# A change to a kernel

A Trainium2 kernel in raw Bass. Each change is traced through the code before it is run; then its result is given, and at the end why.

## The inputs

From the reference program:

~~~python
kernel_name = 'mk_decoder_preln_d1_seqx_r4_5aa9d0'
~~~

The reference program's inputs, by name, type and shape:

~~~text
x: float32 [8, 100, 256]
ctx_1024: float32 [8, 361, 256]
L0_attn_Wq: float32 [256, 256]
L0_attn_bq: float32 [256]
L0_attn_Wk: float32 [256, 256]
L0_attn_bk: float32 [256]
L0_attn_Wv: float32 [256, 256]
L0_attn_bv: float32 [256]
L0_attn_Wo: float32 [256, 256]
L0_attn_bo: float32 [256]
L0_attn_token_positions: int32 [512]
L0_xattn_W: float32 [256, 256]
L0_xattn_b: float32 [256]
L0_ffn_Wg: float32 [256, 8]
L0_ffn_W1: float32 [8, 256, 512]
L0_ffn_W2: float32 [8, 512, 256]
~~~

## The kernel

This version passes the check below. Parts that the changes do not touch are left out, as marked.

~~~python
import concourse.bass as bass
from concourse import mybir
from concourse.alu_op_type import AluOpType as ALU
from contextlib import ExitStack
B, S, D = 8, 100, 256
H, DK = 16, 16
M = 361
E, F = 8, 512
KC = D // 128
FC = F // 128
MC = [128, 128, M - 256]
# ... lines 12 to 17 stand in the diff
NT = (B * S + E * (SLOT - 1)) // SLOT
NL = (B * S + SLOT - 1) // SLOT
R16 = 0
RA, RB = 64, 72
RSP = 80
# ... lines 23 to 30 stand in the diff
    with stack:
        def sb(name, shape, dt=fp32):
            return stack.enter_context(nc.sbuf_tensor(name, shape, dt))
        def pb(name, shape):
            return stack.enter_context(nc.psum_tensor(name, shape, fp32))
        def sem(name):
            return stack.enter_context(nc.semaphore(name))
        xs = sb("xs", [S, B, D])
        wqkv = sb("wqkv", [128, KC, 3 * D])
        wo = sb("wo", [128, KC, D])
        rope_sb = sb("rope_sb", [S, 2, QKW])
        bias = sb("bias", [S, 4 * D])
        wx = sb("wx", [128, KC, D])
        bx = sb("bx", [128, KC])
        wg_sb = sb("wg_sb", [128, KC, E])
        w1_sb = sb("w1_sb", [128, E, KC, F])
        w2_sb = sb("w2_sb", [128, E, FC, D])
# ... lines 48 to 60 stand in the diff
        mx = sb("mx", [128, KC, D])
        wb = sb("wb", [128, KC])
        zero = sb("zero", [SLOT, D])
# ... lines 64 to 73 left out
        z = sb("z", [S, D])
        zT = sb("zT", [128, KC, S])
        t1 = sb("t1", [S, QKW])
# ... lines 77 to 89 stand in the diff
        gT = sb("gT", [128, KC, S])
        cq = sb("cq", [S, 1])
        mx1 = sb("mx1", [S, 1])
# ... lines 93 to 139 left out
        mine = sb("mine", [S, E, B])
        posf = sb("posf", [S, B])
        pos = sb("pos", [S, B], mybir.dt.int32)
# ... lines 143 to 149 stand in the diff
        xg = []
        for i in range(2):
            xg.append(old_ctx[:, taken:taken + D])
# ... lines 153 to 158 left out
        x_sorted = nc.dram_tensor("x_sorted", (NT * SLOT, D), fp32)[:]
        y_sorted = nc.dram_tensor("y_sorted", (NT * SLOT, D), fp32)[:]
        scores = pb("scores", [128, 4, 512])
# ... lines 162 to 167 stand in the diff
                                                     ("stats_made", "mv_made", "veps_made", "rstd_made"))
        z_ready, zT_made, zT_kept = sem("z_ready"), sem("zT_made"), sem("zT_kept")
# ... lines 170 to 178 stand in the diff
        z2_ready, z2T_made, z2T_kept = sem("z2_ready"), sem("z2T_made"), sem("z2T_kept")
        g_made, g_kept, c_kept = sem("g_made"), sem("g_kept"), sem("c_kept")
        a_made, mx_step, nb_ready = sem("a_made"), sem("mx_step"), sem("nb_ready")
        p2_ready, p2T_made, p2T_kept = sem("p2_ready"), sem("p2T_made"), sem("p2T_kept")
        r2_made, al_made, x2_ready = sem("r2_made"), sem("al_made"), sem("x2_ready")
        z3_ready, z3T_made, z3T_kept = sem("z3_ready"), sem("z3T_made"), sem("z3T_kept")
        z3_stored = sem("z3_stored")
        lg_made, lg_kept = sem("lg_made"), sem("lg_kept")
        route_step, lge_ready = sem("route_step"), sem("lge_ready")
        probT_made, half_made, top_made, thr_made, room_made, sel_made = (
            sem(n) for n in ("probT_made", "half_made", "top_made", "thr_made", "room_made", "sel_made"))
        to_probT, to_half, to_top, to_thr, to_room, to_sel = (
            sem(n) for n in ("prob_ready", "probT_kept", "top_ready", "thr8_ready", "counts_ready", "sel_ready"))
        hot_ready, ranks_made, pos_ready, eid_ready = (
            sem(n) for n in ("hot_ready", "ranks_made", "pos_ready", "eid_ready"))
        zeroed, scattered = sem("zeroed"), sem("scattered")
        xg_loaded = [sem(f"xg_loaded{i}") for i in range(2)]
        xT_made, xT_kept, h_made, h_kept = sem("xT_made"), sem("xT_kept"), sem("h_made"), sem("h_kept")
        hT_made, hT_kept, f_made, f_kept = sem("hT_made"), sem("hT_kept"), sem("f_made"), sem("f_kept")
        y_stored, gathered, out_ready = sem("y_stored"), [sem(f"gathered{b}") for b in range(B)], sem("out_ready")
        waited = sem("waited")
        out_done = sem("out_done")
        def pipeline(eng, last_lag, body):
            def at(i):
                return lambda lag: (i - lag) if 0 <= i - lag < B else None
            for i in range(last_lag + 1):
                body(at(i))
            with eng.Fori(last_lag + 1, B) as i:
                body(lambda lag: i - lag if lag else i)
            for i in range(B, B + last_lag):
                body(at(i))
# ... lines 210 to 219 left out
        def at_least(eng, s, value, most=None):
            if isinstance(value, int):
                if most is not None:
                    value = min(value, most)
                if value <= 0:
                    return
            eng.wait_ge(s, value)
        def inverse_deviation(pool, k, b, done):
            pool.wait_ge(mv_made[k], b + 1)
            nc.gpsimd.tensor_add(veps[k][:], mv[k][:, 1:2], eps[:]).then_inc(veps_made[k], 1)
            pool.wait_ge(veps_made[k], b + 1)
            at_least(pool, done, b)
# ... lines 232 to 237 stand in the diff
            sp.dma_start(xs[:, 0, :], x[0]).then_inc(ld["x0"], 16)
            sp.dma_start(idf[:], ident).then_inc(ld["ident"], 16)
# ... lines 240 to 247 stand in the diff
            sp.dma_start(bx[:], b_x).then_inc(ld["wx"], 16)
            sp.dma_start(wg_sb[:], wg).then_inc(ld["wx"], 16)
            sp.dma_start(ctxT[:], ctx_t).then_inc(ld["ctx"], 16)
            for c in range(3):
                sp.dma_start(ctxN[0:MC[c], :, c, :], ctx_n[:, 128 * c:128 * c + MC[c]].rearrange("b p d -> p b d")
                             ).then_inc(ld["ctx"], 16)
            sp.dma_start(rc[:], router_const).then_inc(ld["rc"], 16)
            sp.dma_start(tie[:], tie_order.partition_broadcast(S)).then_inc(ld["rc"], 16)
            sp.dma_start(w1_sb[:].rearrange("p e k f -> p (e k) f"), w1).then_inc(ld["w1"], 16)
# ... lines 257 to 263 stand in the diff
            def load(t, k):
                at_least(sp, xT_made, t - 1)
                sp.dma_start(xg[k][:], x_sorted[bass.ds(t * SLOT, SLOT), :]).then_inc(xg_loaded[k], 16)
            load(0, 0)
            load(1, 1)
            with sp.Fori(2, NT - 1, 2) as t:
                for k in range(2):
                    load(t + k, k)
                    sp.wait_ge(f_kept, t + k - 1)
                    sp.dma_start(y_sorted[bass.ds((t + k - 2) * SLOT, SLOT), :], ya[:, t + k - 2, :]
                                 ).then_inc(y_stored, 16)
            for t in range(NT - 2, NT):
                sp.wait_ge(f_kept, t + 1)
                sp.dma_start(y_sorted[t * SLOT:(t + 1) * SLOT, :], ya[:, t, :]).then_inc(y_stored, 16)
            for b in range(B):
                sp.wait_ge(out_ready, b + 1)
                sp.dma_start(out[b], xs[:, b, :]).then_inc(out_done, 16)
            sp.wait_ge(out_done, 16 * B)
# ... lines 282 to 284 left out
        def _(pool):
            nc.gpsimd.memset(eps[:], EPS).then_inc(pool_set, 1)
# ... lines 287 to 293 stand in the diff
            pool.wait_ge(ld["bias"], 16)
            pool.wait_ge(ld["rope"], 16)
            nc.gpsimd.tensor_mul(rb[:], bias[:, 0:QKW], rope_sb[:, 0])
            for j in range(2):
                last = nc.gpsimd.tensor_mul(swapped(rb2[:])[:, :, j], swapped(bias[:, 0:QKW])[:, :, 1 - j],
# ... lines 299 to 303 left out
            def body(on):
                b = on(0)
                if b is not None and not first(b):
# ... lines 307 to 323 stand in the diff
                if b is not None:
                    inverse_deviation(pool, 2, b, z3_ready)
# ... lines 326 to 329 left out
                if b is not None:
                    pool.wait_ge(z3_ready, b + 1)
                    nc.gpsimd.tensor_copy(z3a[:, b, :], z3[:]).then_inc(z3_stored, 1)
# ... lines 333 to 336 left out
            for b in range(B):
                nc.gpsimd.indirect_dma_start(x_sorted, bass.IndirectOffsetOnAxis(pos[:, b:b + 1], 0),
                                             z3a[:, b, :], None).then_inc(scattered, 16)
            pool.wait_ge(y_stored, 16 * NT)
            for b in range(B):
                nc.gpsimd.indirect_dma_start(yg[:, b, :], None, y_sorted,
                                             bass.IndirectOffsetOnAxis(pos[:, b:b + 1], 0)).then_inc(gathered[b], 16)
        @block.scalar
# ... lines 345 to 384 stand in the diff
            def body(on):
                b = on(1)
                if b is not None:
                    act.wait_ge(z2T_made, b + 1)
                    at_least(act, g_made, b)
                    nc.scalar.copy(zT[:].rearrange("p c s -> p (c s)"), bank[0][:, 0:KC * S]).then_inc(z2T_kept, 1)
                b = on(2)
                if b is not None:
                    act.wait_ge(p2T_made, b + 1)
                    at_least(act, al_made, b)
                    nc.scalar.copy(p2T[:, 0:2].rearrange("p c s -> p (c s)"), bank[3][:, 0:2 * S]
                                   ).then_inc(p2T_kept, 1)
                    nc.scalar.copy(p2T[0:MC[2], 2], bank[3][0:MC[2], 2 * S:3 * S]).then_inc(p2T_kept, 1)
                b = on(1)
                if b is not None:
                    act.wait_ge(g_made, b + 1)
                    at_least(act, a_made, b)
                    for c in range(KC):
                        nc.scalar.activation(gT[:, c], bank[1][:, c * S:(c + 1) * S], ACT.Identity,
                                             bias=wb[:, c:c + 1]).then_inc(g_kept, 1)
                b = on(3)
                if b is not None:
                    act.wait_ge(z3T_made, b + 1)
                    at_least(act, lg_made, b)
                    nc.scalar.copy(z3c[:].rearrange("p c s -> p (c s)"), bank[5][:, 0:KC * S]).then_inc(z3T_kept, 1)
                b = on(1)
                if b is not None:
# ... lines 412 to 414 left out
                    nc.scalar.activation(p2[:], bank[2][0:S, 0:M], ACT.Exp, bias=nb[:],
# ... lines 416 to 418 left out
            nc.scalar.activation(lge[:], lgm[:], ACT.Exp).then_inc(lge_ready, 1)
            def step(i):
# ... lines 421 to 425 left out
                if b is not None:
                    act.wait_ge(f_made, b + 1)
                    nc.scalar.copy(ya[:, b, :], bank[3][:, 0:D]).then_inc(f_kept, 1)
            tile_pipeline(act, step)
        @block.vector
        def _(dve):
            def statistics(k, b, done):
                if first(b):
                    dve.wait_ge(ld["x0"], 16)
                else:
                    dve.wait_ge(ld["x"], 16)
                dve.sem_inc(waited, 1)
                nc.vector.bn_stats(stats[k][:], xs[:, b, :]).then_inc(stats_made[k], 1)
# ... lines 439 to 442 left out
            def normalised(k, b, zb, done, reader):
                dve.wait_ge(rstd_made[k], b + 1)
# ... lines 445 to 455 stand in the diff
                    dve.wait_ge(qk_made, b + 1)
                    at_least(dve, qk_step, b)
                    q = bank[6][0:S, 0:QKW]
                    nc.vector.tensor_tensor(t1[:], q, rope_sb[:, 0], ALU.mult)
                    for j in range(2):
# ... lines 461 to 503 stand in the diff
                nc.vector.tensor_copy(mx[:, c], bank[c][:, 0:D])
                nc.vector.tensor_copy(wb[:, c:c + 1], bank[c][:, D:D + 1])
            nc.vector.tensor_copy(bb[:], bank[0][0:S, D + 1:D + 2]).then_inc(m_kept, 1)
            def body(on):
                b = on(2)
                if b is not None:
                    dve.wait_ge(p2_ready, b + 1)
                    nc.vector.reciprocal(r2[:], l2[:]).then_inc(r2_made, 1)
                    dve.wait_ge(r2_made, b + 1)
                    dve.wait_ge(al_made, b + 1)
                    nc.vector.scalar_tensor_tensor(xs[:, b, :], bank[4][0:S, 0:D], r2[:], xs[:, b, :],
                                                   ALU.mult, ALU.add).then_inc(x2_ready, 1)
# ... lines 516 to 518 left out
                if b is not None:
                    dve.wait_ge(x1_ready, b + 1)
                    statistics(1, b, z2_ready)
                b = on(2)
                if b is not None:
                    normalised(2, b, z3, z3_ready, z3T_made)
                b = on(1)
                if b is not None:
# ... lines 527 to 529 left out
                    nc.vector.tensor_tensor(cq[:], bank[1][0:S, 2 * S:2 * S + 1], bb[:], ALU.add).then_inc(c_kept, 1)
                    dve.wait_ge(a_made, b + 1)
                    nc.vector.tensor_reduce(mx1[:], bank[2][0:S, 0:M], AX.X, ALU.max).then_inc(mx_step, 1)
                    dve.wait_ge(c_kept, b + 1)
                    dve.wait_ge(mx_step, 2 * b + 1)
                    nc.vector.tensor_tensor(mc[:], mx1[:], cq[:], ALU.add).then_inc(mx_step, 1)
                    dve.wait_ge(mx_step, 2 * b + 2)
                    at_least(dve, p2_ready, b)
                    nc.vector.tensor_tensor(nb[:], cq[:], mc[:], ALU.subtract).then_inc(nb_ready, 1)
                b = on(0)
                if b is not None:
                    if first(b):
                        dve.wait_ge(zT_made, B)
                    normalised(1, b, z, z2_ready, z2T_made)
# ... lines 544 to 548 left out
            steps = [0]
            def link(ins):
                steps[0] += 1
                ins.then_inc(route_step, 1)
                dve.wait_ge(route_step, steps[0])
            def over_e(ap):
                return ap.unsqueeze(1).to_broadcast([S, E, B])
# ... lines 556 to 562 left out
            nc.vector.tensor_tensor(prob[:], lge[:].rearrange("p b e -> p e b"), over_e(lrec[:]),
                                    ALU.mult).then_inc(to_probT, 1)
# ... lines 565 to 576 left out
            nc.vector.tensor_reduce(thr8[:], joined[:], AX.X, ALU.min).then_inc(to_thr, 1)
# ... lines 578 to 582 left out
            nc.vector.tensor_tensor_scan(cum[:], ones[:], eq[:], 0.0, ALU.mult, ALU.add).then_inc(to_room, 1)
# ... lines 584 to 590 left out
            link(nc.vector.tensor_reduce(anyone[:], selv.rearrange("p e b -> p b e"), AX.X, ALU.max))
            link(nc.vector.tensor_scalar(free[:], anyone[:], -1.0, 1.0, ALU.mult, ALU.add))
            link(nc.vector.tensor_tensor(selx[:], selv, over_e(free[:]), ALU.max))
            link(nc.vector.tensor_tensor(ps[:], selx[:], prob[:], ALU.mult))
            link(nc.vector.scalar_tensor_tensor(msk[:], selx[:], -1.0, ps[:], ALU.add, ALU.add))
            link(nc.vector.tensor_reduce(best[:], by_b(msk), AX.X, ALU.max))
            link(nc.vector.tensor_tensor(isb[:], msk[:], over_e(best[:]), ALU.is_equal))
            dve.wait_ge(ld["rc"], 64)
            link(nc.vector.tensor_tensor(wt[:], isb[:], tie[:].unsqueeze(2).to_broadcast([S, E, B]), ALU.mult))
            link(nc.vector.tensor_reduce(wmax[:], by_b(wt), AX.X, ALU.max))
# ... lines 601 to 604 left out
            link(nc.vector.tensor_reduce(load_e[:], tot, AX.X, ALU.add))
            link(nc.vector.tensor_tensor(fills[:], load_e[:].unsqueeze(2).to_broadcast([S, E, NL]),
                                         stp[:, 0:NL].unsqueeze(1).to_broadcast([S, E, NL]), ALU.is_gt))
            link(nc.vector.tensor_reduce(tiles_e[:], fills[:], AX.X, ALU.add))
            link(nc.vector.tensor_tensor_scan(end_e[:], one_row[:, 0:E],
                                              tiles_e[:], 0.0, ALU.mult, ALU.add))
            link(nc.vector.tensor_tensor_scan(upto[:].rearrange("p e b -> p (e b)"), one_row[:],
                                              tot.rearrange("p e b -> p (e b)"), 0.0, ALU.mult, ALU.add))
            link(nc.vector.tensor_tensor(past[:], end_e[0:1, :].unsqueeze(1).to_broadcast([1, NT, E]),
                                         stp[0:1, NL:NL + NT].unsqueeze(2).to_broadcast([1, NT, E]), ALU.is_le))
            link(nc.vector.tensor_reduce(eidf[:], past[:], AX.X, ALU.add))
            nc.vector.tensor_scalar(eid[:], eidf[:], float(E - 1), None, ALU.min).then_inc(eid_ready, 1)
            link(nc.vector.tensor_tensor(upto[:], upto[:], tot, ALU.subtract))
            link(nc.vector.tensor_tensor(shift[:], end_e[:], tiles_e[:], ALU.subtract))
            link(nc.vector.scalar_tensor_tensor(shift[:], shift[:], float(SLOT), upto[:, :, 0], ALU.mult, ALU.subtract))
            link(nc.vector.tensor_tensor(place[:], upto[:], count[:, 0], ALU.add))
            link(nc.vector.tensor_tensor(place[:], place[:], shift[:].unsqueeze(2).to_broadcast([S, E, B]), ALU.add))
            link(nc.vector.tensor_tensor(mine[:], place[:], hot[:], ALU.mult))
            link(nc.vector.tensor_reduce(posf[:], by_b(mine), AX.X, ALU.add))
# ... lines 624 to 636 left out
            for b in range(B):
                dve.wait_ge(gathered[b], 16)
                nc.vector.scalar_tensor_tensor(xs[:, b, :], yg[:, b, :], best[:, b:b + 1], xs[:, b, :],
                                               ALU.mult, ALU.add).then_inc(out_ready, 1)
# ... lines 641 to 670 stand in the diff
                    for c in range(KC):
                        last = nc.tensor.transpose(bank[4][:, c * S:(c + 1) * S], o[:, c * 128:(c + 1) * 128],
                                                   idf[0:S, 0:S])
                    last.then_inc(oT_made, 1)
                    if first(b):
# ... lines 676 to 727 stand in the diff
                    heads(0)
                    probs_transposed(2)
                    heads(1)
                    probs_transposed(3)
                    heads(2)
                    heads(3)
# ... lines 734 to 746 stand in the diff
                    mm(bank[c][:, 0:D], wx[:, k, i], wx[:, k, :], start=(k == 0), stop=(k == KC - 1))
                for k in range(KC):
                    mm(bank[c][:, D:D + 1], wx[:, k, i], bx[:, k:k + 1], start=(k == 0), stop=(k == KC - 1))
            for k in range(KC):
                last = mm(bank[0][0:S, D + 1:D + 2], bxw[:, k], bx[:, k:k + 1], start=(k == 0), stop=(k == KC - 1))
            last.then_inc(m_made, 1)
            pe.wait_ge(m_kept, 1)
            pe.wait_ge(ld["ctx"], 64)
            def body(on):
                b = on(1)
                if b is not None:
                    pe.wait_ge(z2_ready, b + 1)
                    at_least(pe, z2T_kept, b)
                    for c in range(KC):
                        last = nc.tensor.transpose(bank[0][:, c * S:(c + 1) * S], z[:, c * 128:(c + 1) * 128],
                                                   idf[0:S, 0:S])
                    last.then_inc(z2T_made, 1)
                b = on(2)
                if b is not None:
                    pe.wait_ge(p2_ready, b + 1)
                    at_least(pe, p2T_kept, 2 * b)
                    for c in range(3):
                        last = nc.tensor.transpose(bank[3][0:MC[c], c * S:(c + 1) * S],
                                                   p2[:, c * 128:c * 128 + MC[c]], idf[0:S, 0:S])
                    last.then_inc(p2T_made, 1)
                b = on(1)
                if b is not None:
# ... lines 774 to 776 left out
                    for j in range(KC):
                        for c in range(KC):
                            mm(bank[1][:, j * S:(j + 1) * S], mx[:, c, 128 * j:128 * j + 128], zT[:, c],
                               start=(c == 0), stop=(c == KC - 1))
                    for c in range(KC):
                        last = mm(bank[1][0:S, 2 * S:2 * S + 1], zT[:, c], wb[:, c:c + 1],
# ... lines 783 to 785 left out
                if b is not None:
                    pe.wait_ge(p2T_kept, 2 * b + 2)
                    at_least(pe, x2_ready, b)
                    for c in range(3):
                        last = mm(bank[4][0:S, 0:D], p2T[0:MC[c], c], ctxN[0:MC[c], b, c, :],
# ... lines 791 to 793 left out
                if b is not None:
                    pe.wait_ge(z3_ready, b + 1)
                    at_least(pe, z3T_kept, b)
                    for c in range(KC):
                        last = nc.tensor.transpose(bank[5][:, c * S:(c + 1) * S], z3[:, c * 128:(c + 1) * 128],
                                                   idf[0:S, 0:S])
# ... lines 800 to 818 left out
            pe.wait_ge(ld["rc"], 64)
# ... lines 820 to 829 left out
            mm(bank[3][0:64, 0:1], rc[0:8, RSP:RSP + 64], thr8[:], start=True, stop=True).then_inc(thr_made, 1)
# ... lines 831 to 835 left out
            nc.tensor.transpose(bank[4][0:S, 0:64], sel[:], idf[0:64, 0:64]).then_inc(sel_made, 1)
# ... lines 837 to 842 left out
            pe.wait_ge(ld["w1"], 16)
            pe.wait_ge(ld["w2"], 16)
            pe.wait_ge(eid_ready, 1)
            def step(i, k):
                a, b = staged(i)
                if a is not None:
# ... lines 849 to 853 left out
                    for c in range(KC):
                        last = nc.tensor.transpose(bank[0][:, c * SLOT:(c + 1) * SLOT],
                                                   xg[k][:, c * 128:(c + 1) * 128], idf[:])
                    last.then_inc(xT_made, 1)
                if b is not None:
                    pe.wait_ge(h_kept, b + 1)
                    at_least(pe, hT_kept, b)
                    for f in range(FC):
                        last = nc.tensor.transpose(bank[2][:, f * SLOT:(f + 1) * SLOT],
                                                   h[:, f * 128:(f + 1) * 128], idf[:])
                    last.then_inc(hT_made, 1)
                if a is not None:
                    e = pe.value_load(eid[0:1, bass.ds(a, 1)], min_val=0, max_val=E - 1)
                    pe.wait_ge(xT_kept, a + 1)
                    for c in range(KC):
                        last = mm(bank[1][:], xT[:, c], w1_sb[:, e, c, :], start=(c == 0), stop=(c == KC - 1))
                    last.then_inc(h_made, 1)
                if b is not None:
# ... lines 872 to 874 left out
                    for f in range(FC):
                        last = mm(bank[3][:, 0:D], hT[:, f], w2_sb[:, e, f, :], start=(f == 0), stop=(f == FC - 1))
# ... lines 877 to 884 left out
def shape_constants():
    import numpy as np
    pos = np.arange(S, dtype=np.float32)[:, None]
    inv = (np.float32(1.0) / np.float32(10000.0) ** (np.arange(0, DK, 2, dtype=np.float32) / np.float32(DK)))
    ang = (pos * inv.astype(np.float32)).astype(np.float32)
    cos = np.repeat(np.cos(ang), 2, axis=1)
    sin = np.repeat(np.sin(ang), 2, axis=1) * np.tile([-1.0, 1.0], DK // 2)
    rope = np.zeros((S, 2, 2, H, DK), np.float32)
# ... lines 893 to 901 stand in the diff
        for b in range(B):
            k = e * B + b
            rc[k, R16 + 16 * (b % 4) + 2 * e + b // 4] = 1
            rc[e, RSP + k] = 1
            rc[k, RTOT + e * B:RTOT + (e + 1) * B] = -1
# ... lines 907 to 913 stand in the diff
            "steps": np.concatenate([SLOT * np.arange(NL), np.arange(NT)]).astype(np.float32)}
def kernel(**inputs):
    import numpy as np
    import concourse.bacc as bacc
    from concourse.bass_utils import run_bass_kernel_spmd
    a = {k: np.asarray(v) for k, v in inputs.items()}
    def chunks(w):
        return w.reshape(-1, 128, w.shape[-1]).transpose(1, 0, 2)
    ctx = a["ctx_1024"]
    data = {
        "x": a["x"],
        "ctx_t": ctx.reshape(B, M, KC, 128).transpose(3, 0, 2, 1),
        "ctx_n": ctx,
        "wqkv_t": chunks(np.concatenate([a["L0_attn_Wq"].T, a["L0_attn_Wk"].T, a["L0_attn_Wv"].T], axis=1)),
        "wo_t": chunks(a["L0_attn_Wo"].T),
        "biases": np.concatenate([a["L0_attn_bq"], a["L0_attn_bk"], a["L0_attn_bv"], a["L0_attn_bo"]]),
        "rope": None,
        "w_x": chunks(a["L0_xattn_W"]),
        "b_x": a["L0_xattn_b"].reshape(KC, 128).T,
# ... lines 933 to 939 stand in the diff
    nc = bacc.Bacc("TRN2", target_bir_lowering=False, num_devices=1)
    arrays, args = {}, []
    for name, value in data.items():
        arrays[name + "_dram"] = np.ascontiguousarray(value)
        args.append(nc.dram_tensor(name + "_dram", arrays[name + "_dram"].shape, mybir.dt.float32,
                                   kind="ExternalInput").ap())
    out = nc.dram_tensor("out_dram", (B, S, D), mybir.dt.float32, kind="ExternalOutput").ap()
# ... lines 947 to 949 left out
~~~

## The check

Each version is built for the chip and then run in the instruction-level simulator with its race detector on. The run must end, and the outputs must be finite and agree with the reference within bounds. A version can fail by a data race, a semaphore race, a deadlock, NaN or inf, wrong values, a read of memory that it has not written, or a refusal by the build. The simulator fills memory that was never written with NaN and refuses most reads of bytes that still belong to an earlier tile.

## Change 1, to the kernel above

~~~diff
--- before.py
+++ after.py
@@ -12,6 +12,7 @@
 CAP = B * S // E
 EPS = 1e-5
 QKW = 2 * D
+STACK = 64 + 3 * DK
 VW = DK + 1
 ROUNDS = (CAP + 7) // 8
 SLOT = 128
@@ -23,8 +24,8 @@
 RTOT, RLOW = 144, 208
 RCW = 272
 def decoder_layer(nc, x, ctx_t, ctx_n, wqkv_t, wo_t, biases, rope, w_x, b_x, wg, w1, w2,
-                  ident, parity, causal, router_const, tie_order, before, steps, out):
-    fp32, bf16 = mybir.dt.float32, mybir.dt.bfloat16
+                  ident, causal, router_const, tie_order, before, steps, out):
+    fp32, bf16, fp16 = mybir.dt.float32, mybir.dt.bfloat16, mybir.dt.float16
     ACT = mybir.ActivationFunctionType
     AX = mybir.AxisListType
     stack = ExitStack()
@@ -48,13 +49,12 @@
         ctxT = sb("ctxT", [128, B, KC, M])
         ctxN = sb("ctxN", [128, B, 3, D])
         idf = sb("idf", [128, 128])
-        par = sb("par", [128, 2])
-        caus = sb("caus", [S, 4 * S])
         rc = sb("rc", [64, RCW])
         bef = sb("bef", [S, 2, S])
         stp = sb("stp", [S, NL + NT])
         tie = sb("tie", [S, E])
         idb = sb("idb", [S, S], bf16)
+        idh = sb("idh", [S, S], fp16)
         causb = sb("causb", [S, 4 * S], bf16)
         rb = sb("rb", [S, QKW])
         rb2 = sb("rb2", [S, QKW])
@@ -77,13 +77,19 @@
         t2 = sb("t2", [S, QKW])
         t3 = sb("t3", [S, QKW])
         qk = sb("qk", [S, QKW])
-        qT = sb("qT", [128, KC, S])
-        kT = sb("kT", [128, KC, 2, S])
-        va = sb("va", [S, H, VW])
+        st = sb("st", [S, 2, H, 4, DK], fp16)
+        sTq = sb("sTq", [128, H // 2, 128], fp16)
+        sTk = sb("sTk", [128, H // 2, S], fp16)
+        v = sb("v", [S, D])
+        vh = sb("vh", [S, H, VW], fp16)
+        vl = sb("vl", [S, H, VW], fp16)
         smax = sb("smax", [S, 4, 4])
-        sm = sb("sm", [S, 4, 4, S])
-        pr = sb("pr", [S, H, S])
-        pT = sb("pT", [S, 2, 4 * S])
+        big = sb("big", [S, 2 * H * S])
+        sm = big[:, 0:H * S].rearrange("p (i h s) -> p i h s", i=4, h=4)
+        pr = big[:, H * S:].rearrange("p (h s) -> p h s", h=H)
+        caus = big[:, H * S:H * S + 4 * S]
+        ph = sb("ph", [S, 2, 4, 128], fp16)
+        pl = sb("pl", [S, 2, 4, 128], fp16)
         rec = sb("rec", [S, H])
         o = sb("o", [S, D])
         oT = sb("oT", [128, KC, S])
@@ -143,7 +149,7 @@
         past = sb("past", [1, NT, E])
         eidf = sb("eidf", [1, NT])
         eid = sb("eid", [1, NT], mybir.dt.int32)
-        z3a = sb("z3a", [S, B, D])
+        z3a = big[:, 0:B * D].rearrange("p (b d) -> p b d", b=B)
         ya = ctxN[:].rearrange("p b c d -> p (b c) d")[:, 0:NT, :]
         old_ctx, taken = ctxT.rearrange("p b k m -> p (b k m)"), B * D
         yg = old_ctx[0:S, 0:B * D].rearrange("p (b d) -> p b d", b=B)
@@ -162,6 +168,7 @@
         bank = [scores[:, i, :] for i in range(4)] + [pb(f"bank{i}", [128, 512])[:] for i in range(4, 8)]
         ld = {n: sem("ld_" + n) for n in
               ("x0", "x", "ident", "wqkv", "rope", "bias", "mask", "wo", "wx", "ctx", "rc", "w1", "w2")}
+        pads_set = sem("pads_set")
         masks_cast, pool_set, rb_step, m_made, m_kept = (sem(n) for n in
                                                          ("masks_cast", "pool_set", "rb_step", "m_made", "m_kept"))
         stats_made, mv_made, veps_made, rstd_made = ([sem(f"{n}{i}") for i in range(3)] for n in
@@ -170,9 +177,11 @@
         qk_made, v_made, v_kept = sem("qk_made"), sem("v_made"), sem("v_kept")
         rope_made, qk_step, qk_ready = sem("rope_made"), sem("qk_step"), sem("qk_ready")
         xb_ready = sem("xb_ready")
+        hi_ready, lo_ready = sem("hi_ready"), sem("lo_ready")
         qkT_made, qkT_kept = sem("qkT_made"), sem("qkT_kept")
+        v_step, v_ready = sem("v_step"), sem("v_ready")
         s_made, smax_made, sm_made, p_ready = sem("s_made"), sem("smax_made"), sem("sm_made"), sem("p_ready")
-        pT_made, pT_kept, av_made = sem("pT_made"), sem("pT_kept"), sem("av_made")
+        pT_made, ph_kept, pT_kept, av_made = (sem(n) for n in ("pT_made", "ph_kept", "pT_kept", "av_made"))
         rec_made, o_ready = sem("rec_made"), sem("o_ready")
         oT_made, oT_kept = sem("oT_made"), sem("oT_kept")
         y_made, x1_ready = sem("y_made"), sem("x1_ready")
@@ -232,6 +241,12 @@
             nc.gpsimd.tensor_tensor(rstd[k][:], veps[k][:], mhalf[:], ALU.pow).then_inc(rstd_made[k], 1)
         def first(b):
             return isinstance(b, int) and b == 0
+        def pT_bank(g):
+            return bank[5 - g % 2][0:S, 0:4 * S].rearrange("p (h s) -> p h s", h=4)
+        def qkT_bank(k):
+            return bank[5 - k].bitcast(fp16)[:, 0:H // 2 * S].rearrange("p (j s) -> p j s", j=H // 2)
+        def head(n):
+            return 2 * (n % (H // 2)) + n // (H // 2)
         block = stack.enter_context(nc.Block())
         @block.sync
         def _(sp):
@@ -240,8 +255,7 @@
             sp.dma_start(wqkv[:], wqkv_t).then_inc(ld["wqkv"], 16)
             sp.dma_start(bias[:], biases.partition_broadcast(S)).then_inc(ld["bias"], 16)
             sp.dma_start(rope_sb[:], rope).then_inc(ld["rope"], 16)
-            sp.dma_start(par[:], parity).then_inc(ld["mask"], 16)
-            sp.dma_start(caus[:], causal).then_inc(ld["mask"], 16)
+            sp.dma_start(caus, causal).then_inc(ld["mask"], 16)
             sp.dma_start(xs[:, 1:, :], x[1:].rearrange("b s d -> s b d")).then_inc(ld["x"], 16)
             sp.dma_start(wo[:], wo_t).then_inc(ld["wo"], 16)
             sp.dma_start(wx[:], w_x).then_inc(ld["wx"], 16)
@@ -257,7 +271,7 @@
             sp.dma_start(w2_sb[:].rearrange("p e k d -> p (e k) d"), w2).then_inc(ld["w2"], 16)
             sp.dma_start(bef[:], before).then_inc(ld["rc"], 16)
             sp.dma_start(stp[:], steps.partition_broadcast(S)).then_inc(ld["rc"], 16)
-            sp.wait_ge(pool_set, 5)
+            sp.wait_ge(pool_set, 4)
             for t in range(NT):
                 sp.dma_start(x_sorted[t * SLOT:(t + 1) * SLOT], zero[:]).then_inc(zeroed, 16)
             sp.wait_ge(scattered, 16 * B)
@@ -287,7 +301,6 @@
             nc.gpsimd.memset(mhalf[:], -0.5).then_inc(pool_set, 1)
             pool.wait_ge(pool_set, 2)
             inverse_deviation(pool, 0, 0, z_ready)
-            nc.gpsimd.memset(va[:], 1.0).then_inc(pool_set, 1)
             nc.gpsimd.memset(ones[:], 1.0)
             nc.gpsimd.memset(one_row[:], 1.0).then_inc(pool_set, 1)
             nc.gpsimd.memset(zero[:], 0.0).then_inc(pool_set, 1)
@@ -307,17 +320,28 @@
                     inverse_deviation(pool, 0, b, z_ready)
                 b = on(1)
                 if b is not None:
+                    vv = v[:].rearrange("p (h d) -> p h d", h=H)
+                    pool.wait_ge(v_step, b + 1)
+                    nc.gpsimd.tensor_sub(vl[:, :, 0:DK], vv, vh[:, :, 0:DK]).then_inc(v_ready, 1)
+                b = on(0)
+                if b is not None:
                     pool.wait_ge(rope_made, b + 1)
                     nc.gpsimd.tensor_add(t3[:], t1[:], t2[:]).then_inc(qk_step, 1)
                     pool.wait_ge(qk_step, b + 1)
-                    at_least(pool, qkT_made, b)
+                    at_least(pool, lo_ready, 2 * b)
                     nc.gpsimd.tensor_add(qk[:], t3[:], rb[:]).then_inc(qk_ready, 1)
-                    nc.gpsimd.tensor_add(xs[:, b, :], xs[:, b, :], bias[:, 3 * D:]).then_inc(xb_ready, 1)
                     if first(b):
                         pool.wait_ge(ld["wx"], 48)
                         for c in range(KC):
                             nc.gpsimd.tensor_copy(bxw[:, c], bx[:, c:c + 1].to_broadcast([128, S])
                                                   ).then_inc(pool_set, 1)
+                    pool.wait_ge(z_ready, b + 1)
+                    nc.gpsimd.tensor_add(xs[:, b, :], xs[:, b, :], bias[:, 3 * D:]).then_inc(xb_ready, 1)
+                    for k in range(2):
+                        pool.wait_ge(hi_ready, 2 * b + k + 1)
+                        nc.gpsimd.tensor_sub(st[:, k, :, 2 - k, :],
+                                             qk[:, k * D:(k + 1) * D].rearrange("p (h d) -> p h d", h=H),
+                                             st[:, k, :, 0, :]).then_inc(lo_ready, 1)
             pipeline(pool, 3, body)
             def body(on):
                 b = on(2)
@@ -345,40 +369,54 @@
         def _(act):
             act.wait_ge(ld["ident"], 16)
             nc.scalar.copy(idb[:], idf[0:S, 0:S]).then_inc(masks_cast, 1)
-            act.wait_ge(ld["mask"], 32)
-            nc.scalar.copy(causb[:], caus[:]).then_inc(masks_cast, 1)
+            nc.scalar.copy(idh[:], idf[0:S, 0:S]).then_inc(masks_cast, 1)
+            act.wait_ge(ld["mask"], 16)
+            nc.scalar.copy(causb[:], caus).then_inc(masks_cast, 1)
             def body(on):
-                b = on(1)
-                if b is not None:
-                    act.wait_ge(zT_made, b + 1)
-                    at_least(act, v_made, b)
-                    nc.scalar.copy(zT[:].rearrange("p c s -> p (c s)"), bank[4][:, 0:KC * S]).then_inc(zT_kept, 1)
                 b = on(3)
                 if b is not None:
                     act.wait_ge(oT_made, b + 1)
                     at_least(act, y_made, b)
                     nc.scalar.copy(oT[:].rearrange("p c s -> p (c s)"), bank[4][:, 0:KC * S]).then_inc(oT_kept, 1)
-                b = on(1)
-                if b is not None:
-                    act.wait_ge(qkT_made, b + 1)
-                    at_least(act, s_made, b)
-                    nc.scalar.copy(qT[:].rearrange("p c s -> p (c s)"), bank[5][:, 0:KC * S]).then_inc(qkT_kept, 1)
-                    for j in range(2):
-                        nc.scalar.activation(kT[:, :, j, :],
-                                             bank[5][:, KC * S:2 * KC * S].rearrange("p (c s) -> p c s", c=KC),
-                                             ACT.Copy, scale=par[:, j:j + 1]).then_inc(qkT_kept, 1)
                 b = on(2)
                 if b is not None:
                     for g in range(4):
                         act.wait_ge(pT_made, 4 * b + g + 1)
                         at_least(act, av_made, 4 * b + g - 1)
-                        nc.scalar.copy(pT[:, g % 2], bank[4 + g % 2][0:S, 0:4 * S]).then_inc(pT_kept, 1)
+                        nc.scalar.copy(ph[:, g % 2, :, 0:S], pT_bank(g)).then_inc(ph_kept, 1)
+                b = on(1)
+                if b is not None:
+                    if first(b):
+                        act.wait_ge(pads_set, 6)
+                    act.wait_ge(v_kept, b + 1)
+                    at_least(act, av_made, 4 * b)
+                    nc.scalar.copy(vh[:, :, 0:DK], v[:].rearrange("p (h d) -> p h d", h=H)).then_inc(v_step, 1)
+                    act.wait_ge(qkT_made, b + 1)
+                    at_least(act, s_made, b)
+                    for k, dst in ((0, sTq[:, :, 0:S]), (1, sTk[:])):
+                        nc.scalar.copy(dst[0:STACK], qkT_bank(k)[0:STACK]).then_inc(qkT_kept, 1)
+                b = on(0)
+                if b is not None:
+                    act.wait_ge(zT_made, b + 1)
+                    at_least(act, v_made, b)
+                    nc.scalar.copy(zT[:].rearrange("p c s -> p (c s)"), bank[5][:, 0:KC * S]).then_inc(zT_kept, 1)
                 b = on(1)
                 if b is not None:
                     act.wait_ge(sm_made, b + 1)
                     at_least(act, pT_made, 4 * b)
-                    nc.scalar.activation(pr[:].rearrange("p h s -> p (h s)"),
-                                         sm[:].rearrange("p i h s -> p (i h s)"), ACT.Exp).then_inc(p_ready, 1)
+                    nc.scalar.activation(pr.rearrange("p h s -> p (h s)"),
+                                         sm.rearrange("p i h s -> p (i h s)"), ACT.Exp).then_inc(p_ready, 1)
+                b = on(0)
+                if b is not None:
+                    if first(b):
+                        act.wait_ge(pads_set, 6)
+                    act.wait_ge(qk_ready, b + 1)
+                    at_least(act, qkT_made, b)
+                    for k in range(2):
+                        nc.scalar.copy(st[:, k, :, 0:2 + k:1 + k, :],
+                                       qk[:, k * D:(k + 1) * D].rearrange("p (h o d) -> p h o d", h=H, o=1
+                                                                          ).to_broadcast([S, H, 2, DK])
+                                       ).then_inc(hi_ready, 1)
             pipeline(act, 3, body)
             act.wait_ge(v_made, B)
             act.wait_ge(m_kept, 1)
@@ -445,11 +483,51 @@
                 at_least(dve, reader, b)
                 nc.vector.tensor_scalar(zb[:], xs[:, b, :], mv[k][:, 0:1], rstd[k][:],
                                         ALU.subtract, ALU.mult).then_inc(done, 1)
+            for t, value in ((st, 0.0), (sTq, 0.0), (vh, 1.0), (vl, 0.0), (ph, 0.0), (pl, 0.0)):
+                nc.vector.memset(t[:], value).then_inc(pads_set, 1)
             def body(on):
                 b = on(0)
                 if b is not None:
                     statistics(0, b, z_ready)
-                b = on(1)
+                b = on(3)
+                if b is not None:
+                    dve.wait_ge(y_made, b + 1)
+                    dve.wait_ge(xb_ready, b + 1)
+                    nc.vector.tensor_tensor(xs[:, b, :], bank[7][0:S, D:2 * D], xs[:, b, :],
+                                            ALU.add).then_inc(x1_ready, 1)
+                b = on(0)
+                if b is not None:
+                    normalised(0, b, z, z_ready, zT_made)
+                b = on(2)
+                if b is not None:
+                    for g in range(4):
+                        dve.wait_ge(ph_kept, 4 * b + g + 1)
+                        nc.vector.tensor_tensor(pl[:, g % 2, :, 0:S], pT_bank(g), ph[:, g % 2, :, 0:S],
+                                                ALU.subtract).then_inc(pT_kept, 1)
+                    dve.wait_ge(av_made, 4 * b + 4)
+                    ov = bank[6][0:S, 0:H * VW].rearrange("p (h d) -> p h d", h=H)
+                    nc.vector.reciprocal(rec[:], ov[:, :, DK]).then_inc(rec_made, 1)
+                    dve.wait_ge(rec_made, b + 1)
+                    at_least(dve, oT_made, b)
+                    nc.vector.tensor_tensor(o[:].rearrange("p (h d) -> p h d", h=H), ov[:, :, 0:DK],
+                                            rec[:].unsqueeze(2).to_broadcast([S, H, DK]),
+                                            ALU.mult).then_inc(o_ready, 1)
+                b = on(1)
+                if b is not None:
+                    if first(b):
+                        dve.wait_ge(ld["bias"], 16)
+                    dve.wait_ge(v_made, b + 1)
+                    at_least(dve, v_ready, b)
+                    nc.vector.tensor_tensor(v[:], bank[7][0:S, 0:D], bias[:, 2 * D:3 * D],
+                                            ALU.add).then_inc(v_kept, 1)
+                    dve.wait_ge(s_made, b + 1)
+                    sv = scores[0:S, :, 0:4 * S].rearrange("p i (h s) -> p i h s", h=4)
+                    nc.vector.tensor_reduce(smax[:], sv, AX.X, ALU.max).then_inc(smax_made, 1)
+                    dve.wait_ge(smax_made, b + 1)
+                    at_least(dve, p_ready, b)
+                    nc.vector.tensor_tensor(sm, sv, smax[:].unsqueeze(3).to_broadcast([S, 4, 4, S]),
+                                            ALU.subtract).then_inc(sm_made, 1)
+                b = on(0)
                 if b is not None:
                     if first(b):
                         dve.wait_ge(ld["rope"], 16)
@@ -461,43 +539,6 @@
                         last = nc.vector.tensor_tensor(swapped(t2[:])[:, :, j], swapped(q)[:, :, 1 - j],
                                                        swapped(rope_sb[:, 1])[:, :, j], ALU.mult)
                     last.then_inc(rope_made, 1)
-                b = on(3)
-                if b is not None:
-                    dve.wait_ge(y_made, b + 1)
-                    dve.wait_ge(xb_ready, b + 1)
-                    nc.vector.tensor_tensor(xs[:, b, :], bank[7][0:S, D:2 * D], xs[:, b, :],
-                                            ALU.add).then_inc(x1_ready, 1)
-                b = on(0)
-                if b is not None:
-                    normalised(0, b, z, z_ready, zT_made)
-                b = on(1)
-                if b is not None:
-                    dve.wait_ge(s_made, b + 1)
-                    sv = scores[0:S, :, 0:4 * S].rearrange("p i (h s) -> p i h s", h=4)
-                    nc.vector.tensor_reduce(smax[:], sv, AX.X, ALU.max).then_inc(smax_made, 1)
-                    dve.wait_ge(smax_made, b + 1)
-                    at_least(dve, p_ready, b)
-                    nc.vector.tensor_tensor(sm[:], sv, smax[:].unsqueeze(3).to_broadcast([S, 4, 4, S]),
-                                            ALU.subtract).then_inc(sm_made, 1)
-                b = on(2)
-                if b is not None:
-                    dve.wait_ge(av_made, 4 * b + 4)
-                    ov = bank[6][0:S, 0:H * VW].rearrange("p (h d) -> p h d", h=H)
-                    nc.vector.reciprocal(rec[:], ov[:, :, DK]).then_inc(rec_made, 1)
-                    dve.wait_ge(rec_made, b + 1)
-                    at_least(dve, oT_made, b)
-                    nc.vector.tensor_tensor(o[:].rearrange("p (h d) -> p h d", h=H), ov[:, :, 0:DK],
-                                            rec[:].unsqueeze(2).to_broadcast([S, H, DK]),
-                                            ALU.mult).then_inc(o_ready, 1)
-                b = on(1)
-                if b is not None:
-                    if first(b):
-                        dve.wait_ge(ld["bias"], 16)
-                        dve.wait_ge(pool_set, 5)
-                    dve.wait_ge(v_made, b + 1)
-                    nc.vector.tensor_tensor(va[:, :, 0:DK], bank[7][0:S, 0:D].rearrange("p (h d) -> p h d", h=H),
-                                            bias[:, 2 * D:3 * D].rearrange("p (h d) -> p h d", h=H),
-                                            ALU.add).then_inc(v_kept, 1)
             pipeline(dve, 3, body)
             dve.wait_ge(m_made, 1)
             for c in range(KC):
@@ -641,30 +682,9 @@
         @block.tensor
         def _(pe):
             mm = nc.tensor.matmul
-            def transposes(dst, src, widths, rows):
-                at = 0
-                for w, dw in widths:
-                    last = nc.tensor.transpose(dst(at, w), src(at, w), idf[0:rows, 0:rows])
-                    at += 1
-                return last
             pe.wait_ge(ld["ident"], 16)
-            pe.wait_ge(masks_cast, 2)
+            pe.wait_ge(masks_cast, 3)
             def body(on):
-                b = on(1)
-                if b is not None:
-                    pe.wait_ge(z_ready, b + 1)
-                    at_least(pe, pT_kept, 4 * b - 5)
-                    for c in range(KC):
-                        last = nc.tensor.transpose(bank[4][:, c * S:(c + 1) * S], z[:, c * 128:(c + 1) * 128],
-                                                   idf[0:S, 0:S])
-                    last.then_inc(zT_made, 1)
-                    if first(b):
-                        pe.wait_ge(ld["wqkv"], 16)
-                    pe.wait_ge(zT_kept, b + 1)
-                    at_least(pe, o_ready, b - 1)
-                    for c in range(KC):
-                        last = mm(bank[6][0:S, 0:QKW], zT[:, c], wqkv[:, c, 0:QKW], start=(c == 0), stop=(c == KC - 1))
-                    last.then_inc(qk_made, 1)
                 b = on(3)
                 if b is not None:
                     pe.wait_ge(o_ready, b + 1)
@@ -676,52 +696,28 @@
                         pe.wait_ge(ld["wo"], 16)
                     pe.wait_ge(oT_kept, b + 1)
                     at_least(pe, v_kept, b + 2, B)
-                    at_least(pe, x1_ready, b)
                     for c in range(KC):
                         last = mm(bank[7][0:S, D:2 * D], oT[:, c], wo[:, c], start=(c == 0), stop=(c == KC - 1))
                     last.then_inc(y_made, 1)
-                b = on(1)
-                if b is not None:
-                    pe.wait_ge(qk_ready, b + 1)
-                    at_least(pe, pT_kept, 4 * b - 4)
-                    for c in range(2 * KC):
-                        last = nc.tensor.transpose(bank[5][:, c * S:(c + 1) * S], qk[:, c * 128:(c + 1) * 128],
-                                                   idf[0:S, 0:S])
-                    last.then_inc(qkT_made, 1)
-                    at_least(pe, sm_made, b)
-                    for i in range(4):
-                        mm(bank[i][0:S, 0:4 * S], idb[:], causb[:], start=True, stop=False)
-                    pe.wait_ge(qkT_kept, 3 * b + 3)
-                    for c in range(KC):
-                        for i in range(4):
-                            r = slice(32 * i, 32 * i + 32)
-                            last = mm(bank[i][0:S, 2 * c * S:2 * (c + 1) * S], qT[r, c, :],
-                                      kT[r, c].rearrange("p j s -> p (j s)"), start=False, stop=(c == KC - 1))
-                    last.then_inc(s_made, 1)
                 b = on(2)
                 if b is not None:
                     pe.wait_ge(p_ready, b + 1)
                     def probs_transposed(g):
-                        if g == 0:
-                            at_least(pe, oT_kept, b)
-                        elif g == 1:
-                            at_least(pe, pT_kept, 4 * b)
-                        else:
+                        if g >= 2:
                             pe.wait_ge(pT_kept, 4 * b + g - 1)
-                        for h in range(4):
-                            last = nc.tensor.transpose(bank[4 + g % 2][0:S, h * S:(h + 1) * S],
-                                                       pr[:, 4 * g + h, :], idf[0:S, 0:S])
+                        for n in range(4):
+                            last = nc.tensor.transpose(pT_bank(g)[:, n, :], pr[:, 4 * g + n, :], idf[0:S, 0:S])
                         last.then_inc(pT_made, 1)
                     def heads(g):
                         pe.wait_ge(pT_kept, 4 * b + g + 1)
                         if g == 0:
-                            pe.wait_ge(v_kept, b + 1)
+                            pe.wait_ge(v_ready, b + 1)
                             at_least(pe, rope_made, b + 2, B)
-                            at_least(pe, o_ready, b)
                         for n in range(4):
-                            h = 8 * (n // 2) + 2 * g + n % 2
-                            last = mm(bank[6][0:S, h * VW:(h + 1) * VW], pT[:, g % 2, n * S:(n + 1) * S],
-                                      va[:, h, :], start=True, stop=True)
+                            h = head(4 * g + n)
+                            for p, w in ((ph, vh), (ph, vl), (pl, vh)):
+                                last = mm(bank[6][:, h * VW:(h + 1) * VW], p[:, g % 2, n, :], w[:, h, :],
+                                          start=(p is ph and w is vh), stop=(p is pl))
                         last.then_inc(av_made, 1)
                     probs_transposed(0)
                     probs_transposed(1)
@@ -734,13 +730,45 @@
                 b = on(1)
                 if b is not None:
                     at_least(pe, x1_ready, b - 1)
+                    at_least(pe, v_kept, b)
                     for c in range(KC):
                         last = mm(bank[7][0:S, 0:D], zT[:, c], wqkv[:, c, QKW:], start=(c == 0), stop=(c == KC - 1))
                     last.then_inc(v_made, 1)
+                    pe.wait_ge(lo_ready, 2 * b + 2)
+                    for k in range(2):
+                        for j in range(H // 2):
+                            last = nc.tensor.transpose(qkT_bank(k)[0:STACK, j, :],
+                                                       st[:, k, 2 * j:2 * j + 2].rearrange("p h n d -> p (h n d)")
+                                                       [:, 0:STACK], idh[:])
+                    last.then_inc(qkT_made, 1)
+                    at_least(pe, sm_made, b)
+                    for i in range(4):
+                        mm(bank[i][0:S, 0:4 * S], idb[:], causb[:], start=True, stop=False)
+                    pe.wait_ge(qkT_kept, 2 * b + 2)
+                    for n in range(H):
+                        r = slice(64 * (n // 8), 64 * (n // 8) + 3 * DK)
+                        last = mm(bank[n // 4][:, n % 4 * S:(n % 4 + 1) * S], sTq[r, n % 8, :], sTk[r, n % 8, :],
+                                  start=False, stop=(n % 4 == 3))
+                    last.then_inc(s_made, 1)
+                b = on(0)
+                if b is not None:
+                    pe.wait_ge(z_ready, b + 1)
+                    for c in range(KC):
+                        last = nc.tensor.transpose(bank[5][:, c * S:(c + 1) * S], z[:, c * 128:(c + 1) * 128],
+                                                   idf[0:S, 0:S])
+                    last.then_inc(zT_made, 1)
+                    if first(b):
+                        pe.wait_ge(ld["wqkv"], 16)
+                    pe.wait_ge(zT_kept, b + 1)
+                    at_least(pe, rope_made, b)
+                    at_least(pe, o_ready, b - 1)
+                    for c in range(KC):
+                        last = mm(bank[6][0:S, 0:QKW], zT[:, c], wqkv[:, c, 0:QKW], start=(c == 0), stop=(c == KC - 1))
+                    last.then_inc(qk_made, 1)
             pipeline(pe, 3, body)
             pe.wait_ge(sm_made, B)
             pe.wait_ge(ld["wx"], 48)
-            pe.wait_ge(pool_set, 7)
+            pe.wait_ge(pool_set, 6)
             for c in range(KC):
                 i = slice(128 * c, 128 * c + 128)
                 for k in range(KC):
@@ -893,9 +921,6 @@
     for k, table in enumerate((cos, sin)):
         rope[:, k, 0] = (table * DK ** -0.5)[:, None, :]
         rope[:, k, 1] = table[:, None, :]
-    parity = np.zeros((128, 2), np.float32)
-    parity[:, 0] = (np.arange(128) // DK) % 2 == 0
-    parity[:, 1] = (np.arange(128) // DK) % 2 == 1
     causal = np.where(np.tril(np.ones((S, S), bool)), 0.0, -1e9).astype(np.float32)
     rc = np.zeros((64, RCW), np.float32)
     for e in range(E):
@@ -907,7 +932,7 @@
             rc[k, RLOW + k + 1:RLOW + (e + 1) * B] = -1
         rc[2 * e, RA + e] = 1
         rc[2 * e + 1, RB + e] = 1
-    return {"rope": rope.reshape(S, 2, QKW), "ident": np.eye(128, dtype=np.float32), "parity": parity,
+    return {"rope": rope.reshape(S, 2, QKW), "ident": np.eye(128, dtype=np.float32),
             "causal": np.tile(causal, (1, 4)), "router_const": rc,
             "tie_order": np.arange(E, 0, -1, dtype=np.float32),
             "before": np.stack([np.triu(np.ones((S, S), np.float32), 1), np.ones((S, S), np.float32)], axis=1),
@@ -933,7 +958,7 @@
         "wg": chunks(a["L0_ffn_Wg"]),
         "w1": a["L0_ffn_W1"].reshape(E * KC, 128, F).transpose(1, 0, 2),
         "w2": a["L0_ffn_W2"].reshape(E * FC, 128, D).transpose(1, 0, 2),
-        "ident": None, "parity": None, "causal": None, "router_const": None, "tie_order": None,
+        "ident": None, "causal": None, "router_const": None, "tie_order": None,
         "before": None, "steps": None,
     }
     data.update(shape_constants())
~~~

### Trace

1. The hunks in order.
- Constants and signature: `STACK = 64 + 3 * DK` = 112, `parity` dropped, `fp16` added.
- Buffers: `par` and the separate `caus` go, `idh` is added. `st, sTq, sTk, v, vh, vl, ph, pl` replace `qT, kT, va, pT`. `big` holds `sm`, `pr`, `caus` and later `z3a`.
- Semaphores: `pads_set, hi_ready, lo_ready, v_step, v_ready, ph_kept`.
- Helpers: `pT_bank` (5 or 4), `qkT_bank` (5 or 4, as fp16), `head`.
- Sync: one mask DMA, `pool_set` wait 5 to 4.
- Pool: `va` memset gone; `vl`, the `lo` halves and the `xb` order are new.
- Scalar: `idh` copy, `ph`, `vh`, stacked copies, `zT` at lag 0, `hi` copies.
- Vector: six memsets, body reordered, `pl` added.
- Tensor: z and qk at lag 0, fp16 scores and heads, several waits removed, `pool_set` 7 to 6.
- Host: `parity` removed.

2. Space. Removed per partition: 8+1600+800+1600+1088+6400+6400+3200+8192 = 29288 bytes. Added: 12800 (`big`) +200+4096+2048+1600+1024+544+544+2048+2048 = 26952. The total shrinks.

3. Does the aliasing in `big` (3200 floats) race? `caus` is columns 1600..1999, inside `pr` (1600..3199). The scalar copy to `causb` increments `masks_cast`, PE waits for 3, and `pr` is written only after `s_made` and `sm_made`. That closes it. `z3a` covers 0..2047. It is written after `z3_ready`, which is raised in the second Vector phase, which starts at `dve.wait_ge(m_made, 1)`. PE raises `m_made` after its whole first pipeline and `sm_made` B, so both `pr` and `sm` are dead.

4. Constant counts. Pool increments: eps, mhalf, one_row, zero = 4, then `bxw` twice = 6. Sync's 4 and PE's 6 agree. Vector lost its own `pool_set` wait. Who orders `ones` and `one_row` before its scans? PE waits for 6 before `m_made`, and Vector waits on `m_made`. Closed. `pads_set` reaches 6, and Scalar waits for it at b=0 before its first `st` write. Pool writes `st` after `hi_ready` and `vl` after `v_step`. The mask gets 16 from one DMA, and Scalar waits for 16.

5. Layout of the stack. A head has four slots of 16. For k=0 the slice `0:2:1` puts hi in slots 0,1 and lo goes to slot 2. For k=1 `0:3:2` puts hi in 0,2 and lo in 1. The products are hi·hi + hi·lo + lo·hi. Transposing 112 columns of heads 2j and 2j+1 puts them at partitions 0..47 and 64..111. Scores use `r = 64*(n//8)`, index n%8, so position n is head 2(n%8)+n//8, exactly `head(n)`. `pr[:, 4g+n]` and `h = head(4 * g + n)` agree. In AV, `vh` has ones in column 16 and `vl` has zeros there, so the sum is ph+pl.

6. Are the fp16 transposes legal in PSUM? Output, input and identity are fp16. The Trainium skill's PSUM page warns that 2-byte transposes write pairs as words. Runs are 100 elements and start at 200j bytes, a multiple of 4, so each lands in place. 8*200 = 1600 bytes fit one bank. Pool reads only SBUF; each Vector instruction has one PSUM input.

7. Row tiles: n=0..7 use rows from 0 into banks 0,1; n=8..15 use rows from 64 into banks 2,3. No bank receives two of these row tiles.

8. The mask matmul writes `bank[i][0:S, 0:4 * S]` with start, then scores write `bank[n // 4][:, ...]` over 128 partitions without start. What happens on partitions 100..127? The start clears all four quadrants. By the skill's PSUM page a write sets bits per quadrant, so on silicon the later matmul may add zero to stale data there. If bits are kept by element, zeros overwrite. Lanes do not mix, and every reader takes `scores[0:S]`; later uses of banks 0..3 in print begin with start. No output can receive those rows. A simulator objection to NaN there remains a residual risk. `bank[6][:, ...]` begins each head with start, and its readers use 0:S.

9. Banks 4 and 5 per iteration i. PE order: oT(i-3) in 4, pT g0..g3(i-2) in 5,4,5,4, qkT(i-1) in 5 and 4, zT(i) in 5. oT is followed by the `oT_kept` wait. g2 and g3 wait for `pT_kept` 4b+1 and 4b+2. Heads(3) waits for 4b+4 before qkT. `qkT_kept` 2b+2 precedes zT, and `zT_kept` precedes the next g0. At i=2 there is no oT, but bank 4's last reader, qkT(0), was waited on at i=1. `pT_kept` comes from Vector after `ph_kept`, so both readers are covered.

10. Bank 6. qk(i) waits for `rope_made` i and `o_ready` i-1, which means o(i-2). Heads(0) of b=i-2 waits for `rope_made` min(i, 8). The removed `at_least(pe, o_ready, b)` there: stage 3 already waited for `o_ready` i-2, which is b. At i=9, b=7, stage 3 waits for 7. Closed.

11. Bank 7 and the removed `at_least(pe, x1_ready, b)`. v(i-1) waits for `x1_ready` i-2, covering y(i-3) of the same iteration, so y of the next is safe up to i=9 (v(7) waited for 6, y(6) needs 6). At i=10, y(7) needs x1(6) to have read the bank, and i=9 has no v. x1(6) is Vector work at the start of its iteration 9, ahead of `pl` and o(7); PE at i=10 waits for `o_ready` 8. The skill's PSUM page states that the Vector queue is strict FIFO, so the bank 7 read precedes. `v_kept` b+2 covers the v half.

12. SBUF reuse. `v(b)` waits for `v_ready` b, which follows both readers. `vh` waits for `av_made` 4b; `vl` follows through `v_step`. `ph` waits for `av_made` 4b+g-1, which is group g-2, and `pl` follows `ph_kept`. `st` hi waits for `qkT_made` b; `qk` waits for `lo_ready` 2b, which follows the Scalar reads through `hi_ready`. `sTq` waits for `s_made` b. `zT(b)` waits for `v_made` b, after both its readers. The `xs` bias add is moved earlier, but `pool.wait_ge(z_ready, b + 1)` puts it after both statistics and normalisation.

13. Deadlock at i=0: stats, rstd, z, zT, qk, rope, Pool qk, hi, lo. The chain runs forward. At i=1: Vector z(1) needs Pool past lo(0), which needs Scalar hi(0). PE v(0), Vector v, Scalar vh, Pool vl; qkT(0) needs `lo_ready` 2; scores, sm, exp; meanwhile Scalar copies zT(1) before exp. Middle i=4: heads(0) of 2 needs `v_ready` 3 and `rope_made` 4, both produced at i=3; Scalar ph(2) precedes vh(3), and PE issues pT and heads before v(3). Vector `pl` precedes v and sm in the same order. Last, i=10: only oT, y and x1. No cycle.

14. Precision: the dropped lo·lo term is near 2^-22 relative, and `p` is at most 1, so fp16 range is safe. The router's selections see changes near fp32 rounding.

15. Forecast: every new buffer and removed wait is covered. The riskiest new access is the 128-partition accumulation over a 100-partition start in step 8, closed by readers limited to `scores[0:S]`; the next is y(7) on bank 7, closed by `pe.wait_ge(o_ready, b + 1)` and Vector's order. A pass is expected.

Verdict before the run: it passes the check (chance of passing: 77 in 100).

### Result

The version read memory that it had not written, or went out of bounds.

~~~text
RuntimeError: Attempt to read data for psum tensor scores (id: 1) accessed memory that's partially uninitialized
~~~

## Trying a fix

Step 8 found this fault. The message's psum tensor `scores` is banks 0 to 3: the mask matmul initialises `bank[i][0:S, 0:4 * S]`, and the scores accumulate onto partitions 100 to 127 too. The mask must cover 128 partitions; widening `idb` keeps the padded `sTq` matmuls.

~~~diff
--- before.py
+++ after.py
@@ -54,5 +54,5 @@
         stp = sb("stp", [S, NL + NT])
         tie = sb("tie", [S, E])
-        idb = sb("idb", [S, S], bf16)
+        idb = sb("idb", [S, 128], bf16)
         idh = sb("idh", [S, S], fp16)
         causb = sb("causb", [S, 4 * S], bf16)
@@ -369,5 +369,5 @@
         def _(act):
             act.wait_ge(ld["ident"], 16)
-            nc.scalar.copy(idb[:], idf[0:S, 0:S]).then_inc(masks_cast, 1)
+            nc.scalar.copy(idb[:], idf[0:S, :]).then_inc(masks_cast, 1)
             nc.scalar.copy(idh[:], idf[0:S, 0:S]).then_inc(masks_cast, 1)
             act.wait_ge(ld["mask"], 16)
@@ -744,5 +744,5 @@
                     at_least(pe, sm_made, b)
                     for i in range(4):
-                        mm(bank[i][0:S, 0:4 * S], idb[:], causb[:], start=True, stop=False)
+                        mm(bank[i][:, 0:4 * S], idb[:], causb[:], start=True, stop=False)
                     pe.wait_ge(qkT_kept, 2 * b + 2)
                     for n in range(H):
~~~

Columns 100 to 127 of the identity's first 100 rows are zero, so the start matmul writes finite zeros to the missing partitions and leaves the first 100 unchanged. `idb` grows by 56 bytes per partition, well inside the space the change freed. Counts and waits stay. A left-out use of `idb`, or a later fault in the bank 7 or router steps that the stop hid, remains possible but less likely than a pass. Chance of passing: 85 in 100.

The patched version passed the check.

The run confirms that opening the group over 128 partitions removes the refusal; the patched version was not run on a chip. The patch cures the fault, keeps the padded `sTq` and adds no wait. "The mask must cover 128 partitions" is too strong: `sTq[r, n % 8, 0:S]` written to `bank[n // 4][0:S, ...]` would also match the mask, but it would give up the wide score matmul. The printed lines show no other use of `idb`; the lines left out cannot be read here, and the run reported no fault from them.

## Why change 1 failed

By the Trainium skill's PSUM page, `has_written` acts per 32-partition quadrant and column, so the mask matmul's write to partitions 96..99 also sets the bits that govern the rest of that quadrant. This rule decides the case. Before the change `qT[r, c, :]` had S columns, and mask and scores both wrote `bank[i][0:S, ...]`.

On a chip the failing version would add to stale values there. The printed score readers take `scores[0:S]`, and the later matmuls printed for these banks open with a start, so no printed output changes.

The trace in hindsight. Step 8 reached the place and the right bit rule, then closed it with "No output can receive those rows" and left the objection as "a residual risk". It assumed that only a consumer's read counts. An accumulating matmul reads its destination. The check lists a read of unwritten memory as a failure by itself, and the simulator fills unwritten memory with NaN and follows the written bits. `0:S` under the start against `:` under `start=False` at b=0 was enough to forecast this failure. Step 15 calls the same access closed for the same reason, and that is false too. The alternative it offered, bits kept per element, contradicts the measured trn2 rule.

Step 7 is incomplete. It counts only score matmuls, while the mask matmul, on rows 0..99, also writes banks 2 and 3 before the scores from row 64. The patched version keeps that order, and no race was reported in it.

The byte sums in step 2 recount correctly to 29288 and 26952. The `at_least(pe, x1_ready, b)` whose removal step 11 discusses is absent from the patched version too.

To carry over. When a change alters the output partitions of any matmul in an accumulation group, as a wider stationary operand does, compare the output partitions of the group's `start=True` matmul with those of every later one. In a partly covered quadrant the bits of unwritten partitions are set too, so the accumulation reads them even if nobody uses the result.
